# A change to a kernel

A Trainium2 kernel in raw Bass. Each change is traced through the code before it is run; then its result is given, and at the end why.

## The inputs

From the reference program:

~~~python
kernel_name = 'mk_conv_attn_hybrid_d2_conv_nhwc256_8cb289'
~~~

The reference program's inputs, by name, type and shape:

~~~text
x: float32 [8, 32, 32, 256]
L0_conv_conv_w: float32 [3, 3, 256, 192]
L0_conv_conv_b: float32 [192]
L0_conv_qkv_w: float32 [256, 192]
L0_conv_qkv_b: float32 [192]
L0_conv_attn_w: float32 [64, 64]
L0_conv_attn_b: float32 [64]
L0_conv_key_rel_w: float32 [63, 8]
L0_conv_key_rel_h: float32 [63, 8]
L1_attn_W_q: float32 [256, 128]
L1_attn_W_k: float32 [256, 128]
L1_attn_W_v: float32 [256, 128]
L1_attn_W_o: float32 [128, 256]
L1_attn_b_o: float32 [256]
L1_ffn_Wr: float32 [256, 8]
L1_ffn_br: float32 [8]
L1_ffn_W1: float32 [8, 256, 512]
L1_ffn_b1: float32 [8, 512]
L1_ffn_W2: float32 [8, 512, 256]
L1_ffn_b2: float32 [8, 256]
L1_ffn_gamma: float32 [256]
L1_ffn_beta: float32 [256]
~~~

## The kernel

This version passes the check below. Parts that the changes do not touch are left out, as marked.

~~~python
import concourse.bass as bass
from concourse import mybir
from contextlib import ExitStack
f32 = mybir.dt.float32
f32r = mybir.dt.float32r
ALU = mybir.AluOpType
ACT = mybir.ActivationFunctionType
AX = mybir.AxisListType
P = 128
B, H, W, C = 8, 32, 32, 256
TOK = H * W
TT = TOK // P
KC = C // P
NH, DH = 8, 8
DK = NH * DH
CONV_OUT = C - DK
TAPS = 9
HP, WP = H + 2, W + 2
HALF = TOK // 2
GROUPS = 2
HG = NH // GROUPS
REL = 2 * W - 1
GN_SIZE = 8
U = 128
E, F, TOPK = 8, 512, 2
FC = F // P
FIRST = B // 2
def bits(ap):
    return ap.bitcast(f32)
def make_identity(nc, pool, ident, made):
    nc.gpsimd.memset(ident, 0.0)
    pool.drain()
    nc.gpsimd.affine_select(out=ident, in_=ident, compare_op=ALU.not_equal, fill=1.0, base=0,
                            pattern=[[-1, P]], channel_multiplier=1).then_inc(made, 1)
def newton(nc, dve, rstd, var, tmp):
    nc.vector.tensor_tensor(tmp, rstd, rstd, ALU.mult)
    dve.drain()
    nc.vector.tensor_tensor(tmp, tmp, var, ALU.mult)
    dve.drain()
    nc.vector.tensor_scalar(tmp, tmp, -0.5, 1.5, ALU.mult, ALU.add)
# ... lines 41 to 47 stand in the diff
        ident = sb("c_ident", [P, P])
        gavg = sb("c_gavg", [P, P])
        fold = sb("c_fold", [P, DK])
        w_st = bits(hl[:]).rearrange("p a b n -> p (a b n)")[:, 0:KC * TAPS * CONV_OUT].rearrange(
            "p (k t o) -> p k t o", k=KC, t=TAPS)
# ... lines 53 to 71 left out
        st6 = sb("c_st6", [P, KC, 2, 6])
# ... lines 73 to 78 left out
        rstd = sb("c_rstd", [P, KC])
        tmp = sb("c_tmp", [P, KC])
# ... lines 81 to 84 left out
        vT = sb("c_vT", [P, TOK])
        va = sb("c_va", [P, TT, NH, 32])
        acc = [ctx.enter_context(nc.psum_tensor(f"c_acc{i}", [P, HALF], f32)) for i in range(4)]
        wide = [ctx.enter_context(nc.psum_tensor(f"c_wide{i}", [P, TOK], f32)) for i in range(2)]
        w_loaded, w_split, consts = sem("c_w_loaded"), sem("c_w_split"), sem("c_consts")
        w0_high, w0_split = [sem(f"c_w0_high{k}") for k in range(KC)], sem("c_w0_split")
        kr_loaded, rows_loaded, masks = sem("c_kr_loaded"), sem("c_rows_loaded"), sem("c_masks")
        x_loaded, x_turned, xT_ready = sem("c_x_loaded"), sem("c_x_turned"), sem("c_xT_ready")
# ... lines 93 to 102 left out
        UNITS = [("kq", 0), ("conv0", 0), ("kq", 1), ("conv0", 1), ("v", 0), ("conv1", 0), ("v", 1), ("conv1", 1)]
# ... lines 104 to 108 left out
        before = lambda b: FIRST * len(UNITS) + (b - FIRST) * len(UNITS_REL) if later(b) else b * len(UNITS)
# ... lines 110 to 128 left out
        with nc.Block() as block:
# ... lines 130 to 384 left out
            def _(pe):
                def turn(p, first=False):
# ... lines 387 to 437 left out
                def image(b, s, prefetch):
# ... lines 439 to 450 left out
                    for t in range(TT):
                        m = nc.tensor.matmul(wide[1][:, t * DK:(t + 1) * DK], vT[:, t * P:(t + 1) * P], fold[:],
                                             start=True, stop=True)
                    m.then_inc(va_turned, 1)
                for free in unit_read:
                    pe.sem_inc(free, 1)
                pe.sem_inc(va_turned, 1)
                pe.wait_ge(consts, 2)
                turn(0, first=True)
# ... lines 460 to 466 stand in the diff
    ROW_Q = 2 * W + H
    ROW_M = ROW_Q + 3 * DH
    with ExitStack() as ctx:
        sb = lambda name, shape, dt=f32: ctx.enter_context(nc.sbuf_tensor(name, shape, dt))
        sem = lambda name: ctx.enter_context(nc.semaphore(name))
        ident = sb("a_ident", [P, P])
        ones_hot = sb("a_ones_hot", [P, HALF])
        qf = [sb(f"a_qf{i}", [P, HG, 2, TOK], f32r) for i in range(BUFS - 1)]
        qf.append(q_all[:].rearrange("p (h a) n -> p h a n", a=2))
        kf = [sb(f"a_kf{i}", [P, HG, TOK], f32r) for i in range(BUFS - 1)]
# ... lines 477 to 482 left out
        max_loaded = [sem(f"a_max_loaded{h}") for h in range(HG)]
# ... lines 484 to 486 left out
        out_ready, out_stored = sem("a_out_s"), sem("a_out_stored")
# ... lines 488 to 503 left out
        def all_groups(eng, period):
            steps = (NG - 3) // BUFS
# ... lines 506 to 542 left out
        def first_pass_maxima(dve, n, whole, only=None):
# ... lines 544 to 562 left out
        def first_pass(pe, n, j, whole, s, half, va_after=0):
# ... lines 564 to 574 left out
        LAST = B - FIRST
        RELS = [(wh, g) for g in range(GROUPS) for wh in range(2)]
# ... lines 577 to 584 left out
        rel_stored = [sem(f"a_rel_stored{r}") for r in range(len(RELS))]
# ... lines 586 to 589 left out
        with (nc.sbuf_tensor("a_hl", [P, 2, LAST, TOK], f32r) as own_hl, nc.psum_tensor("a_rel0", [P, 4, LAST, W], f32) as r0,
              nc.psum_tensor("a_rel1", [P, 4, LAST, W], f32) as r1, nc.psum_tensor("a_rel2", [P, 4, LAST, W], f32) as r2,
              nc.psum_tensor("a_rel3", [P, 4, LAST, W], f32) as r3, nc.Block() as block):
# ... lines 593 to 595 left out
            def _(sp):
                load_queries(sp, 0, 0)
                sp.wait_ge(built[0], 1)
                load_keys(sp, 0, 0)
                sp.wait_ge(first_stored, 32 * len(RELS))
                load_queries(sp, 1, 1)
                sp.wait_ge(built[1], 1)
                load_keys(sp, 1, 1)
                for r, (wh, g) in enumerate(RELS):
                    sp.wait_ge(rel_lo, RU * (r + 1))
                    for part in range(2):
                        sp.dma_start(rel_d[FIRST:B, g, wh, part].rearrange("b p n -> p b n"), bits(hl[r % 2][:, part])).then_inc(rel_stored[r], 16)
                maxima(sp, 0, 0, True)
                for stored in rel_stored:
                    sp.wait_ge(stored, 32)
            @block.gpsimd
            def _(pool):
                nc.gpsimd.memset(ones_hot[:], 0.0)
                pool.drain()
                xs, ys = [[0, H // 2], [-1, W]], [[-1, H // 2], [0, W]]
                for base, pattern in ((ROW_W[0], xs), (ROW_W[1], xs), (ROW_H[0], ys), (ROW_H[1], ys), (ROW_M, [[0, HALF]])):
                    nc.gpsimd.affine_select(out=ones_hot[:], in_=ones_hot[:], compare_op=ALU.not_equal, fill=1.0, base=-base,
                                            pattern=pattern, channel_multiplier=1)
                    pool.drain()
                nc.gpsimd.sem_inc(made, 1)
                make_identity(nc, pool, ident[:], made)
            @block.scalar
            def _(act):
                for r, (wh, g) in enumerate(RELS):
                    if r == 1:
                        act.wait_ge(made, 1)
                        for h in range(HG):
                            last = nc.scalar.activation(kf[1][:, h].rearrange("p (a n) -> p a n", a=2), both_halves, ACT.Copy)
                        last.then_inc(built[1], 1)
                        act.wait_ge(first_stored, 32 * len(RELS))
                    elif r:
                        act.wait_ge(rel_stored[r - 2], 32)
                    for n in range(RU):
                        act.wait_ge(rel_done, r * RU + n + 1)
                        nc.scalar.activation(rel_target(hl[r % 2][:, 0], wh, n), rel_ps[n % BANKS][:], ACT.Copy).then_inc(rel_hi, 1)
            @block.vector
            def _(dve):
                dve.wait_ge(made, 1)
                for h in range(HG):
                    last = nc.vector.tensor_copy(kf[0][:, h].rearrange("p (a n) -> p a n", a=2), both_halves)
                last.then_inc(built[0], 1)
                for what, i, n in order:
                    if what == "rel":
                        dve.wait_ge(rel_hi, i * RU + n + 1)
                        wh = RELS[i][0]
                        nc.vector.tensor_tensor(rel_target(hl[i % 2][:, 1], wh, n), rel_ps[n % BANKS][:],
                                                rel_target(bits(hl[i % 2][:, 0]), wh, n), ALU.subtract).then_inc(rel_lo, 1)
                    elif what == "logits":
                        logits_max(dve, 0, n, 0, n)
                    else:
                        first_pass_maxima(dve, 0, True, i)
            @block.tensor
            def _(pe):
                for what, i, n in order:
                    if what == "rel":
# ... lines 656 to 658 left out
                        for j in range(4):
                            c = 4 * n + j
                            q = q_all[:, FIRST:B, c::W] if wh == 0 else q_all[:, FIRST:B, c * W:(c + 1) * W]
                            for k, bdp in enumerate((bd_hi, bd_lo)):
                                m = nc.tensor.matmul(rel_ps[n % BANKS][:, j], bdp[:, wh, g, HG * (W - 1 - c):HG * (2 * W - 1 - c)], q,
# ... lines 664 to 667 left out
                        pe.wait_ge(made, 2)
                        pe.wait_ge(loaded[0], 16 * (LOADS - 1))
                    for half in range(2):
                        if what == "logits":
                            logits(pe, 0, 0, n, 0, n, half)
# ... lines 673 to 678 stand in the diff
        st = [ctx.enter_context(nc.psum_tensor(f"a_st{i}", [P, HALF], f32)) for i in range(2)]
        pv = ctx.enter_context(nc.psum_tensor("a_pv", [P, TOK], f32))
        with nc.Block() as block:
            @block.sync
            def _(sp):
# ... lines 684 to 691 left out
                def load_v(n, j):
                    sp.dma_start(va[j][:].rearrange("p t h c -> p (t h c)"), va_d.rearrange("b g p c -> (b g) p c")[n]).then_inc(loaded[j], 16)
# ... lines 694 to 700 left out
                def store(n):
                    sp.wait_ge(out_ready, n * 2 + 4)
                    sp.dma_start(att_d.rearrange("b g p n -> (b g) p n")[n], out[:]).then_inc(out_stored, 16)
                sp.sem_inc(out_stored, 16)
                for n in range(BUFS - 1):
                    load_v(n, n)
                sp.dma_start(bits(kf[BUFS - 1][:]).rearrange("p h (a n) -> p (h a) n", a=2),
                             ones_hot[:].rearrange("p (a n) -> p a n", a=1).to_broadcast([P, 2 * HG, HALF])).then_inc(built[BUFS - 1], 16)
# ... lines 709 to 714 stand in the diff
                    cols = slice(half * HALF, (half + 1) * HALF)
                    act.wait_ge(pv_done, n * 2 * TT + 2 * TT + 3 + half)
                    if half == 0:
                        act.wait_ge(out_stored, n * 16 + 16)
                    nc.scalar.activation(out[:, cols], pv[:, cols], ACT.Copy).then_inc(out_ready, 1)
                def period(n, j, more, ahead):
                    for u in range(NS):
                        t, h, half = u // (2 * HG), u // 2 % HG, u % 2
                        act.wait_ge(st_done, n * NS + u + 1)
                        if h == half == 0:
                            act.wait_ge(pv_done, n * 2 * TT + 2 * t + 2)
                        nc.scalar.activation(probs[:, t % 2, h, half * HALF:(half + 1) * HALF], st[half][:], ACT.Exp
                                             ).then_inc(exp_done, 1)
                        if u in (3, 7) and not (isinstance(n, int) and n == 0):
                            copy_out(n - 1, u // 4)
                all_groups(act, period)
                for half in range(2):
                    copy_out(NG - 1, half)
            @block.vector
            def _(dve):
                def period(n, j, more, ahead):
                    if more:
                        first_pass_maxima(dve, n + 1, ahead)
                all_groups(dve, period)
            @block.tensor
            def _(pe):
# ... lines 741 to 748 left out
                def weighted(n, j, t, half):
# ... lines 750 to 753 left out
                    if t == 0:
                        pe.wait_ge(out_ready, n * 2 + half + 1)
# ... lines 756 to 773 left out
                                for half in range(2):
                                    first_pass(pe, n + 1, (j + 1) % BUFS, ahead, step, half)
                pe.sem_inc(exp_done, 2)
                pe.sem_inc(pv_done, 4)
                pe.sem_inc(out_ready, 2)
# ... lines 779 to 785 stand in the diff
        sem = lambda name: ctx.enter_context(nc.semaphore(name))
        QT = TT // 2
        ident = sb("b_ident", [P, P])
        wp = sb("b_wp", [P, GROUPS, DK])
        pb = sb("b_pb", [P, 1])
        w_st = sb("b_w_st", [P, KC, 3, U])
        w_hi, w_lo = sb("b_w_hi", [P, KC, 3, U], f32r), sb("b_w_lo", [P, KC, 3, U], f32r)
        wo = sb("b_wo", [P, C])
        bo = sb("b_bo", [P, C])
# ... lines 795 to 799 left out
        st6, mv = sb("b_st6", [P, QT, 6]), sb("b_mv", [P, QT, 2])
        var, rstd, tmp, shift = (sb(f"b_{n}", [P, 2, QT]) for n in ("var", "rstd", "tmp", "shift"))
# ... lines 802 to 813 left out
        t_sb = [sb(f"b_t{j}", [P, QT, C]) for j in range(2)]
# ... lines 815 to 821 left out
        consts, proj_loaded, w_loaded, w_split = sem("b_consts"), sem("b_proj_loaded"), sem("b_w_loaded"), sem("b_w_split")
# ... lines 823 to 829 left out
        var_ready, rstd_ready, shift_ready, u_ready, res_ready = (sem(f"b_{n}_s") for n in ("var", "rstd", "shift", "u", "res"))
# ... lines 831 to 876 left out
        half = lambda j: slice(j * HALF, (j + 1) * HALF)
# ... lines 878 to 880 left out
        by_tile = lambda ap: ap.rearrange("p (t c) -> p t c", t=2)
        by_chunk = lambda ap: ap.rearrange("p (c n) -> p c n", c=KC)
        with nc.Block() as block:
# ... lines 884 to 979 left out
            def _(pool):
                nc.gpsimd.memset(wp[:], 0.0).then_inc(consts, 1)
                make_identity(nc, pool, ident[:], consts)
                def run(steps):
                    for what, k, n, s in steps:
                        if what == "proj":
                            pool.wait_ge(att_loaded[k], n * (16 * (1 + GROUPS)) + 16 * (1 + GROUPS))
                            nc.gpsimd.tensor_tensor(att[k][:], att[k][:], rsb[k][:], ALU.mult).then_inc(norm_ready, 1)
                        if what == "apply":
                            x1 = xb[s][:, k * QT:(k + 1) * QT, :]
                            pool.wait_ge(u_ready, n * 2 + k + 1)
                            nc.gpsimd.tensor_tensor(x1, x1, u[:], ALU.add)
                            pool.drain()
                            pool.wait_ge(w_loaded, 16 * 5)
                            nc.gpsimd.tensor_tensor(x1, x1, bo_all, ALU.add).then_inc(res_ready, 1)
                bo_all = bo[:].rearrange("p (a c) -> p a c", a=1).to_broadcast([P, QT, C])
                all_images(pool, run)
# ... lines 997 to 1141 left out
            def _(pe):
                def run(steps):
                    for what, k, n, s in steps:
# ... lines 1145 to 1215 left out
                        elif what == "turn":
                            pe.wait_ge(v_ready, n * 2 + k // 2 + 1)
                            pe.wait_ge(c_read, n * NCS + c_at("turn", k) + 1)
                            for t in range(2):
                                for c in range(KC):
                                    m = nc.tensor.transpose(by_chunk(c_ps[:])[:, c, tile(t)], v2[:, (2 * k + t) % QT, tile(c)], ident[:])
                            m.then_inc(c_done, 1)
                pe.sem_inc(exp_done, 1)
                pe.sem_inc(pT_ready, 1)
                pe.sem_inc(o_read, 1)
                pe.sem_inc(a_read, 1)
                pe.sem_inc(b_read, 1)
                pe.sem_inc(c_read, 1)
# ... lines 1229 to 1235 stand in the diff
        sem = lambda name: ctx.enter_context(nc.semaphore(name))
        parts = sb("r2_parts", [P, B, KC, TT // 2])
        vm = sb("r2_vm", [P, KC, B])
        wr = sb("r2_wr", [P, KC, E])
        br = sb("r2_br", [B, E])
        ones = sb("r2_ones", [B, B])
        lg, rw, scale = sb("r2_lg", [B, E]), sb("r2_rw", [B, E]), sb("r2_scale", [B, E])
        nmax, total = sb("r2_nmax", [B, 1]), sb("r2_total", [B, 1])
        best, idx = sb("r2_best", [B, 8]), sb("r2_idx", [B, 8], mybir.dt.uint32)
        wts = sb("r2_wts", [B, TOPK])
# ... lines 1246 to 1250 left out
        with nc.Block() as block:
            @block.sync
            def _(sp):
                sp.dma_start(parts[:].rearrange("p b c f -> p b (c f)"), vsum_d.rearrange("b p c f -> p b (c f)")).then_inc(loaded, 16)
                sp.dma_start(wr[:], w_r.rearrange("(c p) e -> p c e", p=P)).then_inc(loaded, 16)
                sp.dma_start(br[:], b_r.rearrange("(a e) -> a e", a=1).to_broadcast([B, E])).then_inc(loaded, 16)
                sp.wait_ge(chosen, 1)
                sp.dma_start(wts_d, wts[:]).then_inc(stored, 16)
                sp.dma_start(idx_d, idx[:, 0:TOPK]).then_inc(stored, 16)
                sp.wait_ge(stored, 32)
            @block.scalar
            def _(act):
                for i, (out, in_) in enumerate(((rw, lg), (rw, lg), (wts, best[:, 0:TOPK]))):
                    act.wait_ge(max_ready, i + 1)
                    nc.scalar.activation(out[:], in_ if i == 2 else in_[:], ACT.Exp, bias=nmax[:], accum_out=total[:]
                                         ).then_inc(exp_ready, 1)
            @block.vector
            def _(dve):
# ... lines 1269 to 1295 left out
                softmax(wts[:], best[:, 0:TOPK], 2).then_inc(chosen, 1)
            @block.tensor
            def _(pe):
                pe.wait_ge(vm_ready, 1)
                for c in range(KC):
                    m = nc.tensor.matmul(logits[:], vm[:, c, :], wr[:, c, :], start=c == 0, stop=c == KC - 1)
                m.then_inc(logits_done, 1)
# ... lines 1303 to 1309 stand in the diff
        sem = lambda name: ctx.enter_context(nc.semaphore(name))
# ... lines 1311 to 1326 stand in the diff
        b2w = [sb(f"x_b2w{s}", [P, KC]) for s in range(2)]
        vT = [sb(f"x_vT{s}", [P, KC, TOK]) for s in range(2)]
# ... lines 1329 to 1351 stand in the diff
                steps.append(("hidden", k, b, s))
                if k >= LATE:
                    steps.append(("expert", k - LATE, b, s))
                elif before:
                    steps.append(("expert", UNITS - LATE + k, b - 1, 1 - s))
# ... lines 1357 to 1385 stand in the diff
                out_v = out.rearrange("b h w c -> b (h w) c").rearrange("b (t p) c -> b p t c", p=P)
                t_v = t_d.rearrange("b (t p) c -> b p t c", p=P)
                def load_tokens(n, s, first=False):
                    if not first:
                        sp.wait_ge(z_ready, n * 2)
                        sp.nop(nofuse=True)
                    sp.dma_start(vT[s][:], vT_d[n].rearrange("c p n -> p c n")).then_inc(v_loaded, 16)
                    sp.dma_start(wts[s][:], wts_d[n].rearrange("(a k) -> a k", a=1).to_broadcast([P, TOPK])).then_inc(small_loaded, 16)
                def load_experts(n, s, first=False):
                    sp.dma_start(idx[:], idx_d[n].rearrange("(a k) -> a k", a=1)).then_inc(idx_loaded, 16)
                    if first:
                        load_tokens(n, s, first)
                    sp.wait_ge(idx_loaded, n * 16 + 16)
# ... lines 1399 to 1411 stand in the diff
                        for k, e in enumerate(chosen):
                            sp.dma_start(b1_sb[s][:, k], b1[e].rearrange("(c p) -> p c", p=P)).then_inc(small_loaded, 16)
                            sp.dma_start(b2_sb[s][:, k], b2[e].rearrange("(c p) -> p c", p=P)).then_inc(small_loaded, 16)
                def load_t(n, j, first=False):
                    if not first:
                        sp.wait_ge(out_stored, n * 32 + j * 16)
                        sp.nop(nofuse=True)
                    sp.dma_start(t_sb[:], t_v[n, :, j * HT:(j + 1) * HT, :]).then_inc(t_loaded, 16)
                def store(n, j):
                    sp.wait_ge(out_ready, n * 2 + j + 2)
                    sp.nop(nofuse=True)
                    sp.dma_start(out_v[n, :, j * HT:(j + 1) * HT, :], t_sb[:]).then_inc(out_stored, 16)
# ... lines 1424 to 1432 left out
                load_t(0, 0, first=True)
                sp.dma_start(gam[:], gamma.rearrange("(a c) -> a c", a=1).to_broadcast([P, C])).then_inc(rows_loaded, 16)
                sp.dma_start(bet[:], beta.rearrange("(a c) -> a c", a=1).to_broadcast([P, C])).then_inc(rows_loaded, 16)
                image(0, 0, False, True)
                with sp.Fori(1, B - 2, 2) as b:
                    image(b, 1, True, True)
                    image(b + 1, 0, True, True)
                image(B - 1, 1, True, False)
                store(B - 1, 1)
# ... lines 1442 to 1463 stand in the diff
            def _(act):
                def run(steps):
                    for what, k, n, s in steps:
                        if what == "split":
# ... lines 1468 to 1540 stand in the diff
                def run(steps):
                    for what, k, n, s in steps:
# ... lines 1543 to 1588 stand in the diff
def build(nc, a, out):
    def scratch(name, shape, dt=f32):
        return nc.dram_tensor(name, shape, dt, kind="Internal").ap()
    mixT_d = scratch("mixT_d", (B, KC, P, TOK))
    kq_d = scratch("kq_d", (B, GROUPS, 2, 2, HG * DH, TOK))
    rel_d = scratch("rel_d", (B, GROUPS, 2, 2, P, TOK))
    va_d = scratch("va_d", (B, GROUPS, P, TT * HG * 32))
    att_d = scratch("att_d", (B, GROUPS, P, TOK))
    rsum_d = scratch("rsum_d", (B, GROUPS, HG, TOK))
    t_d = scratch("t_d", (B, TOK, C))
    vT_d = scratch("vT_d", (B, KC, P, TOK))
    vsum_d = scratch("vsum_d", (B, P, KC, TT // 2))
    wts_d, idx_d = scratch("wts_d", (B, TOPK)), scratch("idx_d", (B, TOPK), mybir.dt.uint32)
    with (nc.sbuf_tensor("shared", [P, 2, FIRST, TOK], f32r) as shared,
          nc.sbuf_tensor("q_all", [P, B, TOK], f32r) as q_all,
          nc.sbuf_tensor("bd_hi", [P, 2, GROUPS, REL * HG], f32r) as bd_hi,
          nc.sbuf_tensor("bd_lo", [P, 2, GROUPS, REL * HG], f32r) as bd_lo,
          nc.semaphore("rel_first_stored") as first_stored):
# ... lines 1607 to 1627 left out
~~~

## The check

Each version is built for the chip and then run in the instruction-level simulator with its race detector on. The run must end, and the outputs must be finite and agree with the reference within bounds. A version can fail by a data race, a semaphore race, a deadlock, NaN or inf, wrong values, a read of memory that it has not written, or a refusal by the build. The simulator fills memory that was never written with NaN and refuses most reads of bytes that still belong to an earlier tile.

## Change 1, to the kernel above

~~~diff
--- before.py
+++ after.py
@@ -41,7 +41,7 @@
     dve.drain()
     nc.vector.tensor_tensor(rstd, rstd, tmp, ALU.mult)
     dve.drain()
-def conv_phase(nc, x, conv_w, conv_b, qkv_w, qkv_b, rel_w, rel_h, q_all, bd_hi, bd_lo, hl, rel_stored, mixT_d, kq_d, rel_d, va_d):
+def convolutions(nc, x, conv_w, conv_b, qkv_w, qkv_b, rel_w, rel_h, q_all, bd_hi, bd_lo, hl, rel_stored, mixT_d, kq_d, rel_d, va_d):
     with ExitStack() as ctx:
         sb = lambda name, shape, dt=f32: ctx.enter_context(nc.sbuf_tensor(name, shape, dt))
         sem = lambda name: ctx.enter_context(nc.semaphore(name))
@@ -460,7 +460,7 @@
                 group_mean(0)
                 group_dev(0)
                 all_images(pe, image)
-def attention_phase(nc, q_all, bd_hi, bd_lo, shared, first_stored, kq_d, rel_d, va_d, att_d):
+def attention(nc, q_all, bd_hi, bd_lo, shared, first_stored, kq_d, rel_d, va_d, att_d, w1, w2, w_d):
     NG = B * GROUPS
     BUFS = 3
     ROW_W, ROW_H = (0, W), (2 * W, 2 * W + H // 2)
@@ -673,6 +673,9 @@
                         else:
                             first_pass(pe, 0, 0, True, i, half, va_after=16)
         kf.append(sb(f"a_kf{BUFS - 1}", [P, HG, TOK], f32r))
+        w_st = sb("a_w_st", [P, F])
+        w_hi, w_lo = bd_hi[:].rearrange("p w g n -> p (w g n)")[:, 0:F], bd_lo[:].rearrange("p w g n -> p (w g n)")[:, 0:F]
+        w_loaded, w_split, w_stored = sem("a_w_loaded"), sem("a_w_split"), sem("a_w_stored")
         va = [sb(f"a_va{i}", [P, TT, HG, 32]) for i in range(BUFS)]
         probs = bits(shared[:])
         out = sb("a_out", [P, TOK])
@@ -709,6 +712,29 @@
                 all_groups(sp, period)
                 store(NG - 1)
                 sp.wait_ge(out_stored, 16 * (NG + 1))
+            @block.gpsimd
+            def _(pool):
+                w1_v = w1.rearrange("e (c p) f -> e c p f", p=P)
+                w2_v = w2.rearrange("e (h c p) d -> e h p c d", h=2, p=P)
+                for e in range(E):
+                    for i in range(4):
+                        n = 4 * e + i
+                        if n:
+                            pool.wait_ge(w_split, n)
+                        if i < 2:
+                            pool.dma_start(w_st[:], w1_v[e, i]).then_inc(w_loaded, 16)
+                        else:
+                            pool.dma_start(w_st[:].rearrange("p (c d) -> p c d", c=2), w2_v[e, i - 2]).then_inc(w_loaded, 16)
+                        pool.wait_ge(w_loaded, 16 * (n + 1))
+                        if n:
+                            pool.wait_ge(w_stored, 32 * n)
+                        nc.gpsimd.tensor_copy(w_hi, w_st[:])
+                        pool.drain()
+                        nc.gpsimd.tensor_tensor(w_lo, w_st[:], bits(w_hi), ALU.subtract).then_inc(w_split, 1)
+                        pool.wait_ge(w_split, n + 1)
+                        for part, buf in enumerate((w_hi, w_lo)):
+                            pool.dma_start(w_d[e, :, i, part], bits(buf)).then_inc(w_stored, 16)
+                pool.wait_ge(w_stored, 32 * 4 * E)
             @block.scalar
             def _(act):
                 def copy_out(n, half):
@@ -779,7 +805,7 @@
                 all_groups(pe, period)
                 for half in range(2):
                     weighted(NG - 1, (NG - 1) % BUFS, TT - 1, half)
-def self_attention_phase(nc, x, attn_w, attn_b, w_q, w_k, w_v, w_o, b_o, mixT_d, att_d, rsum_d, t_d, vT_d, vsum_d):
+def self_attention(nc, x, attn_w, attn_b, w_q, w_k, w_v, w_o, b_o, mixT_d, att_d, rsum_d, t_d, vT_d, vsum_d):
     with ExitStack() as ctx:
         sb = lambda name, shape, dt=f32: ctx.enter_context(nc.sbuf_tensor(name, shape, dt))
         ps = lambda name, n: ctx.enter_context(nc.psum_tensor(name, [P, n], f32))
@@ -1229,7 +1255,7 @@
                 pe.wait_ge(consts, 2)
                 pe.wait_ge(proj_loaded, 16 * (NH + 1))
                 all_images(pe, run)
-def router_phase(nc, w_r, b_r, vsum_d, wts_d, idx_d):
+def router(nc, w_r, b_r, vsum_d, wts_d, idx_d):
     CAPACITY = float(-(-B * TOK * 5 // (4 * E)))
     with ExitStack() as ctx:
         sb = lambda name, shape, dt=f32: ctx.enter_context(nc.sbuf_tensor(name, shape, dt))
@@ -1303,7 +1329,7 @@
                 pe.wait_ge(made, 1)
                 pe.wait_ge(rw_ready, 1)
                 nc.tensor.matmul(loads[:], ones[:], rw[:], start=True, stop=True).then_inc(loads_done, 1)
-def expert_phase(nc, w1, b1, w2, b2, gamma, beta, t_d, vT_d, wts_d, idx_d, out):
+def experts(nc, b1, b2, gamma, beta, t_d, vT_d, wts_d, idx_d, w_d, out):
     with ExitStack() as ctx:
         sb = lambda name, shape, dt=f32: ctx.enter_context(nc.sbuf_tensor(name, shape, dt))
         ps = lambda name, n: ctx.enter_context(nc.psum_tensor(name, [P, n], f32))
@@ -1311,16 +1337,13 @@
         HT = TT // 2
         UNITS = 2 * TOPK * FC
         LATE = 3
-        NW = 2 * TOPK
         HB = 4
+        GB = 3
         ident = sb("x_ident", [P, P])
         gam, bet = sb("x_gam", [P, C]), sb("x_bet", [P, C])
+        power = sb("x_power", [P, HT])
         idx = sb("x_idx", [1, TOPK], mybir.dt.uint32)
-        w1_st, w2_st = sb("x_w1_st", [P, TOPK, KC, F]), sb("x_w2_st", [P, TOPK, FC, C])
-        w1_hi = [sb(f"x_w1_hi{s}", [P, TOPK, KC, F], f32r) for s in range(2)]
-        w1_lo = [sb(f"x_w1_lo{s}", [P, TOPK, KC, F], f32r) for s in range(2)]
-        w2_hi = [sb(f"x_w2_hi{s}", [P, TOPK, FC, C], f32r) for s in range(2)]
-        w2_lo = [sb(f"x_w2_lo{s}", [P, TOPK, FC, C], f32r) for s in range(2)]
+        w = [sb(f"x_w{s}", [P, TOPK, 4, 2, F], f32r) for s in range(2)]
         b1_sb = [sb(f"x_b1{s}", [P, TOPK, FC]) for s in range(2)]
         b2_sb = [sb(f"x_b2{s}", [P, TOPK, KC]) for s in range(2)]
         wts = [sb(f"x_wts{s}", [P, TOPK]) for s in range(2)]
@@ -1329,23 +1352,24 @@
         v_hi = [sb(f"x_v_hi{s}", [P, KC, TOK], f32r) for s in range(2)]
         v_lo = [sb(f"x_v_lo{s}", [P, KC, TOK], f32r) for s in range(2)]
         t_sb = sb("x_t", [P, HT, C])
-        hid = [sb(f"x_hid{i}", [P, HALF]) for i in range(2)]
+        hid = [sb(f"x_hid{i}", [P, HALF]) for i in range(GB)]
         h_hi = [sb(f"x_h_hi{i}", [P, HALF], f32r) for i in range(HB)]
         h_lo = [sb(f"x_h_lo{i}", [P, HALF], f32r) for i in range(HB)]
         z = sb("x_z", [P, KC, HALF])
         zt = sb("x_zt", [P, HT, C])
         st6, mv = sb("x_st6", [P, HT, 6]), sb("x_mv", [P, HT, 2])
-        var, rstd, tmp = sb("x_var", [P, HT]), sb("x_rstd", [P, HT]), sb("x_tmp", [P, HT])
+        var, rstd, shift = sb("x_var", [P, HT]), sb("x_rstd", [P, HT]), sb("x_shift", [P, HT])
         h_ps = [ps(f"x_h_ps{i}", HALF) for i in range(2)]
         y_ps = [[ps(f"x_y_ps{j}{c}", HALF) for c in range(KC)] for j in range(2)]
         z_ps = [ps(f"x_z_ps{i}", 2 * C) for i in range(2)]
         consts, idx_loaded, small_loaded, v_loaded = (sem(f"x_{n}") for n in ("consts", "idx_l", "small_l", "v_l"))
-        w_loaded = [sem(f"x_w_loaded{i}") for i in range(NW)]
+        w_loaded = [[sem(f"x_w_loaded{s}{i}") for i in range(2 * TOPK)] for s in range(2)]
         rows_loaded, t_loaded = sem("x_rows_l"), sem("x_t_l")
-        whi_ready, w_split, vhi_ready, v_split = sem("x_whi_s"), sem("x_w_split"), sem("x_vhi_s"), sem("x_v_split")
-        h_done, hid_ready, h_split, y_done = sem("x_h_done"), sem("x_hid_s"), sem("x_h_split"), sem("x_y_done")
-        z_ready, turned, zt_ready = sem("x_z_s"), sem("x_turned"), sem("x_zt_s")
-        var_ready, rstd_ready, normed_ready, out_ready, out_stored = (sem(f"x_{n}") for n in ("var_s", "rstd_s", "normed_s", "out_s", "out_stored"))
+        vhi_ready, v_split = sem("x_vhi_s"), sem("x_v_split")
+        h_done, hid_ready, hhi_ready, h_split, y_done = (sem(f"x_{n}") for n in ("h_done", "hid_s", "hhi_s", "h_split", "y_done"))
+        z_ready, turned, power_ready = sem("x_z_s"), sem("x_turned"), sem("x_power_s")
+        var_ready, rstd_ready, shift_ready, normed_ready, out_ready, out_stored = (
+            sem(f"x_{n}") for n in ("var_s", "rstd_s", "shift_s", "normed_s", "out_s", "out_stored"))
         def period(b, s, before, after):
             steps = []
             for k in range(UNITS):
@@ -1357,29 +1381,26 @@
                 j = k // (UNITS // 2)
                 if before or j:
                     n, q = (b, s) if j else (b - 1, 1 - s)
-                    what = {LATE - 1: "sum", LATE + 1: "turn", LATE + 2: "stats", LATE + 3: "rsqrt", LATE + 4: "norm"}.get(k % (UNITS // 2))
+                    what = {LATE - 1: "sum", LATE: "turn", LATE + 1: "stats", LATE + 2: "shift", LATE + 3: "norm", LATE + 4: "final"}.get(k % (UNITS // 2))
                     if what:
                         steps.append((what, 1 - j, n, q))
-                if k == UNITS - 4 and after:
-                    steps.append(("split", 0, b + 1, 1 - s))
-                if 0 <= k - UNITS // 2 < NW and after:
-                    steps.append(("weights", k - UNITS // 2, b + 1, 1 - s))
+                if k >= UNITS - 4 and k < UNITS - 4 + KC and after:
+                    steps.append(("split", k - UNITS + 4, b + 1, 1 - s))
             return steps
         def all_images(eng, run):
-            run([("split", 0, 0, 0)] + [("weights", i, 0, 0) for i in range(NW)])
+            run([("split", c, 0, 0) for c in range(KC)])
             run(period(0, 0, False, True))
             with eng.Fori(1, B - 1, 2) as b:
                 run(period(b, 1, True, True))
                 run(period(b + 1, 0, True, True))
             run(period(B - 1, 1, True, False))
             run([("expert", UNITS - LATE + k, B - 1, 1) for k in range(LATE)])
-            run([(what, 1, B - 1, 1) for what in ("sum", "turn", "stats", "rsqrt", "norm")])
+            run([(what, 1, B - 1, 1) for what in ("sum", "turn", "stats", "shift", "norm", "final")])
         half = lambda j: slice(j * HALF, (j + 1) * HALF)
         tile = lambda t: slice(t * P, (t + 1) * P)
-        def weight(i, s):
-            k, second = i // 2, i % 2
-            return [w[:, k] for w in ((w2_st, w2_hi[s], w2_lo[s]) if second else (w1_st, w1_hi[s], w1_lo[s]))]
         unit = lambda k: (k // (UNITS // 2), k // FC % TOPK, k % FC)
+        by_tile = lambda i: z_ps[i // 2][:, i % 2 * C:(i % 2 + 1) * C]
+        SMALL = 16 * (2 * TOPK + 1)
         with nc.Block() as block:
             @block.sync
             def _(sp):
@@ -1399,13 +1420,14 @@
                     sp.nop(nofuse=True)
                     chosen = [sp.value_load(idx[0:1, k:k + 1], min_val=0, max_val=E - 1) for k in range(TOPK)]
                     if not first:
-                        sp.wait_ge(w_split, n * NW)
+                        sp.wait_ge(y_done, n * UNITS - UNITS + HB)
                         sp.nop(nofuse=True)
                     for k, e in enumerate(chosen):
-                        sp.dma_start(w1_st[:, k], w1[e].rearrange("(c p) f -> p c f", p=P)).then_inc(w_loaded[2 * k], 16)
-                        sp.dma_start(w2_st[:, k], w2[e].rearrange("(c p) d -> p c d", p=P)).then_inc(w_loaded[2 * k + 1], 16)
+                        for second in range(2):
+                            sp.dma_start(bits(w[s][:, k, 2 * second:2 * second + 2]), w_d[e, :, 2 * second:2 * second + 2]
+                                         ).then_inc(w_loaded[s][2 * k + second], 16)
                     if not first:
-                        sp.wait_ge(small_loaded, n * (16 * (2 * TOPK + 1)))
+                        sp.wait_ge(small_loaded, n * SMALL)
                         sp.nop(nofuse=True)
                         load_tokens(n, s)
                     with nc.allow_non_contiguous_dma(reason="biases of an expert, a word per partition"):
@@ -1442,22 +1464,12 @@
                 sp.wait_ge(out_stored, 32 * B)
             @block.gpsimd
             def _(pool):
-                wide = lambda row: row[:].rearrange("p (a c) -> p a c", a=1).to_broadcast([P, HT, C])
                 def run(steps):
                     for what, k, n, s in steps:
-                        if what == "weights":
-                            pool.wait_ge(whi_ready, n * NW + k + 1)
-                            st, hi, lo = weight(k, s)
-                            nc.gpsimd.tensor_tensor(lo, st, bits(hi), ALU.subtract).then_inc(w_split, 1)
-                        if what == "norm":
-                            pool.wait_ge(rows_loaded, 32)
-                            pool.wait_ge(normed_ready, n * 2 + k + 1)
-                            nc.gpsimd.tensor_tensor(zt[:], zt[:], wide(gam), ALU.mult)
-                            pool.drain()
-                            nc.gpsimd.tensor_tensor(zt[:], zt[:], wide(bet), ALU.add)
-                            pool.drain()
-                            pool.wait_ge(t_loaded, n * 32 + k * 16 + 16)
-                            nc.gpsimd.tensor_tensor(t_sb[:], t_sb[:], zt[:], ALU.add).then_inc(out_ready, 1)
+                        if what == "shift":
+                            pool.wait_ge(var_ready, n * 2 + k + 1)
+                            nc.gpsimd.tensor_tensor(rstd[:], var[:], power[:], ALU.pow).then_inc(rstd_ready, 1)
+                nc.gpsimd.memset(power[:], -0.5)
                 make_identity(nc, pool, ident[:], consts)
                 all_images(pool, run)
             @block.scalar
@@ -1468,73 +1480,71 @@
                             act.wait_ge(v_loaded, n * 16 + 16)
                             if not (isinstance(n, int) and n == 0):
                                 act.wait_ge(y_done, n * UNITS - UNITS + HB)
-                            nc.scalar.activation(v_hi[s][:], vT[s][:], ACT.Copy).then_inc(vhi_ready, 1)
-                        if what == "weights":
-                            act.wait_ge(w_loaded[k], n * 16 + 16)
-                            st, hi, lo = weight(k, s)
-                            nc.scalar.activation(hi, st, ACT.Copy).then_inc(whi_ready, 1)
+                            nc.scalar.activation(v_hi[s][:, k], vT[s][:, k], ACT.Copy).then_inc(vhi_ready, 1)
                         if what == "hidden":
                             j, e, f = unit(k)
                             act.wait_ge(h_done, n * UNITS + k + 1)
                             act.wait_ge(h_split, n * UNITS + k + 1)
                             if k == 0:
-                                act.wait_ge(small_loaded, n * (16 * (2 * TOPK + 1)) + 16 * (2 * TOPK + 1))
-                            nc.scalar.activation(hid[k % 2][:], h_ps[k % 2][:], ACT.Gelu, bias=b1_sb[s][:, e, f:f + 1]
+                                act.wait_ge(small_loaded, n * SMALL + SMALL)
+                            nc.scalar.activation(hid[k % GB][:], h_ps[k % 2][:], ACT.Gelu, bias=b1_sb[s][:, e, f:f + 1]
                                                  ).then_inc(hid_ready, 1)
-                        if what == "turn":
-                            for i in range(2):
-                                act.wait_ge(turned, n * 4 + k * 2 + i + 1)
-                                if i == 0:
-                                    act.wait_ge(out_ready, n * 2 + k + 1)
-                                nc.scalar.activation(zt[:, 2 * i:2 * i + 2, :], z_ps[i][:].rearrange("p (t c) -> p t c", t=2),
-                                                     ACT.Copy).then_inc(zt_ready, 1)
-                        if what == "rsqrt":
-                            nc.scalar.preload_act_table_set("natural_log_exp_and_others")
-                            act.wait_ge(var_ready, n * 2 + k + 1)
-                            nc.scalar.activation(rstd[:], var[:], ACT.Ln)
                             act.drain()
-                            nc.scalar.activation(rstd[:], rstd[:], ACT.Exp, scale=-0.5).then_inc(rstd_ready, 1)
+                            act.wait_ge(y_done, n * UNITS + k + 1)
+                            nc.scalar.activation(h_hi[k % HB][:], hid[k % GB][:], ACT.Copy, scale=wts[s][:, e:e + 1]).then_inc(hhi_ready, 1)
+                        if what == "norm":
+                            act.wait_ge(shift_ready, n * 2 + k + 1)
+                            act.wait_ge(out_ready, n * 2 + k + 1)
+                            for i in range(HT):
+                                last = nc.scalar.activation(zt[:, i, :], by_tile(i), ACT.Identity, bias=shift[:, i:i + 1], scale=rstd[:, i:i + 1])
+                            last.then_inc(normed_ready, 1)
                 all_images(act, run)
             @block.vector
             def _(dve):
+                row = lambda r: r[:].rearrange("p (a c) -> p a c", a=1).to_broadcast([P, HT, C])
                 def run(steps):
                     for what, k, n, s in steps:
                         if what == "split":
-                            dve.wait_ge(vhi_ready, n + 1)
-                            nc.vector.tensor_tensor(v_lo[s][:], vT[s][:], bits(v_hi[s][:]), ALU.subtract).then_inc(v_split, 1)
-                            dve.wait_ge(small_loaded, n * (16 * (2 * TOPK + 1)) + 16 * (2 * TOPK + 1))
-                            nc.vector.tensor_scalar(b2w[s][:], b2_sb[s][:, 0], wts[s][:, 0:1], None, ALU.mult)
-                            dve.drain()
-                            nc.vector.scalar_tensor_tensor(b2w[s][:], b2_sb[s][:, 1], wts[s][:, 1:2], b2w[s][:], ALU.mult, ALU.add)
+                            dve.wait_ge(vhi_ready, n * KC + k + 1)
+                            nc.vector.tensor_tensor(v_lo[s][:, k], vT[s][:, k], bits(v_hi[s][:, k]), ALU.subtract).then_inc(v_split, 1)
+                            if k == 0:
+                                dve.wait_ge(small_loaded, n * SMALL + SMALL)
+                                nc.vector.tensor_scalar(b2w[s][:], b2_sb[s][:, 0], wts[s][:, 0:1], None, ALU.mult)
+                                dve.drain()
+                                nc.vector.scalar_tensor_tensor(b2w[s][:], b2_sb[s][:, 1], wts[s][:, 1:2], b2w[s][:], ALU.mult, ALU.add)
                         if what == "hidden":
                             j, e, f = unit(k)
-                            dve.wait_ge(hid_ready, n * UNITS + k + 3)
-                            dve.wait_ge(y_done, n * UNITS + k + 1)
-                            nc.vector.tensor_scalar(h_hi[k % HB][:], hid[k % 2][:], wts[s][:, e:e + 1], None, ALU.mult)
-                            dve.drain()
-                            nc.vector.scalar_tensor_tensor(h_lo[k % HB][:], hid[k % 2][:], wts[s][:, e:e + 1], bits(h_hi[k % HB][:]),
+                            dve.wait_ge(hhi_ready, n * UNITS + k + 1)
+                            nc.vector.scalar_tensor_tensor(h_lo[k % HB][:], hid[k % GB][:], wts[s][:, e:e + 1], bits(h_hi[k % HB][:]),
                                                            ALU.mult, ALU.subtract).then_inc(h_split, 1)
                         if what == "sum":
                             dve.wait_ge(y_done, n * UNITS + (k + 1) * (UNITS // 2) + HB)
+                            dve.wait_ge(turned, n * 2 + k)
                             for c in range(KC):
                                 last = nc.vector.scalar_tensor_tensor(z[:, c, :], y_ps[k][c][:], b2w[s][:, c:c + 1], vT[s][:, c, half(k)],
                                                                       ALU.add, ALU.add)
                             last.then_inc(z_ready, 1)
                         if what == "stats":
-                            dve.wait_ge(zt_ready, n * 4 + k * 2 + 4)
+                            dve.wait_ge(turned, n * 2 + k + 1)
                             for i in range(HT):
-                                nc.vector.bn_stats(st6[:, i, :], zt[:, i, :])
+                                nc.vector.bn_stats(st6[:, i, :], by_tile(i))
                             dve.drain()
                             for i in range(HT):
                                 nc.vector.bn_aggr(mv[:, i, :], st6[:, i, :])
                             dve.drain()
                             nc.vector.tensor_scalar(var[:], mv[:, :, 1], 1e-5, None, ALU.add).then_inc(var_ready, 1)
+                        if what == "shift":
+                            dve.wait_ge(rstd_ready, n * 2 + k + 1)
+                            nc.vector.scalar_tensor_tensor(shift[:], mv[:, :, 0], -1.0, rstd[:], ALU.mult, ALU.mult).then_inc(shift_ready, 1)
                         if what == "norm":
-                            dve.wait_ge(rstd_ready, n * 2 + k + 1)
-                            newton(nc, dve, rstd[:], var[:], tmp[:])
-                            for i in range(HT):
-                                last = nc.vector.tensor_scalar(zt[:, i, :], zt[:, i, :], mv[:, i, 0:1], rstd[:, i:i + 1], ALU.subtract, ALU.mult)
-                            last.then_inc(normed_ready, 1)
+                            dve.wait_ge(rows_loaded, 32)
+                            dve.wait_ge(t_loaded, n * 32 + k * 16 + 16)
+                            nc.vector.tensor_tensor(t_sb[:], t_sb[:], row(bet), ALU.add)
+                        if what == "final":
+                            dve.wait_ge(normed_ready, n * 2 + k + 1)
+                            nc.vector.tensor_tensor(zt[:], zt[:], row(gam), ALU.mult)
+                            dve.drain()
+                            nc.vector.tensor_tensor(t_sb[:], t_sb[:], zt[:], ALU.add).then_inc(out_ready, 1)
                 all_images(dve, run)
             @block.tensor
             def _(pe):
@@ -1543,46 +1553,68 @@
                         if what == "hidden":
                             j, e, f = unit(k)
                             if k == 0:
-                                pe.wait_ge(v_split, n + 1)
+                                pe.wait_ge(v_split, n * KC + KC)
                             if j == f == 0:
-                                pe.wait_ge(w_split, n * NW + 2 * e + 1)
+                                pe.wait_ge(w_loaded[s][2 * e], (n - s) * 8 + 16)
                             pe.wait_ge(hid_ready, n * UNITS + k + 1)
                             i = 0
                             for c in range(KC):
-                                for w, v in ((w1_hi, v_hi), (w1_hi, v_lo), (w1_lo, v_hi)):
-                                    m = nc.tensor.matmul(h_ps[k % 2][:], w[s][:, e, c, tile(f)], v[s][:, c, half(j)],
+                                for part, v in ((0, v_hi), (0, v_lo), (1, v_hi)):
+                                    m = nc.tensor.matmul(h_ps[k % 2][:], w[s][:, e, c, part, tile(f)], v[s][:, c, half(j)],
                                                          start=i == 0, stop=i == 3 * KC - 1)
                                     i += 1
                             m.then_inc(h_done, 1)
                         if what == "expert":
                             j, e, f = unit(k)
-                            pe.wait_ge(h_split, n * UNITS + k + 3)
+                            pe.wait_ge(h_split, n * UNITS + k + 4)
                             if j == f == 0:
-                                pe.wait_ge(w_split, n * NW + 2 * e + 2)
+                                pe.wait_ge(w_loaded[s][2 * e + 1], (n - s) * 8 + 16)
                             if k % (UNITS // 2) == 0:
                                 pe.wait_ge(z_ready, n * 2 + j + 1)
                             first, last = e + f == 0, e == TOPK - 1 and f == FC - 1
                             for c in range(KC):
-                                for i, (w, h) in enumerate(((w2_hi, h_hi), (w2_hi, h_lo), (w2_lo, h_hi))):
-                                    m = nc.tensor.matmul(y_ps[j][c][:], w[s][:, e, f, tile(c)], h[k % HB][:],
-                                                         start=first and i == 0, stop=last and i == 2)
+                                for i, (part, h) in enumerate(((0, h_hi), (0, h_lo), (1, h_hi))):
+                                    m = nc.tensor.matmul(y_ps[j][c][:], w[s][:, e, 2 + f // 2, part, f % 2 * C + c * P:f % 2 * C + (c + 1) * P],
+                                                         h[k % HB][:], start=first and i == 0, stop=last and i == 2)
                             m.then_inc(y_done, 1)
                         if what == "turn":
                             pe.wait_ge(z_ready, n * 2 + k + 3)
-                            for i in range(2):
-                                pe.wait_ge(zt_ready, n * 4 + k * 2 + i + 1)
-                                for t in range(2):
-                                    for c in range(KC):
-                                        m = nc.tensor.transpose(z_ps[i][:, t * C + c * P:t * C + (c + 1) * P], z[:, c, tile(2 * i + t)], ident[:])
-                                m.then_inc(turned, 1)
+                            pe.wait_ge(normed_ready, n * 2 + k)
+                            for i in range(HT):
+                                for c in range(KC):
+                                    m = nc.tensor.transpose(by_tile(i)[:, tile(c)], z[:, c, tile(i)], ident[:])
+                            m.then_inc(turned, 1)
                 pe.sem_inc(hid_ready, 2)
-                pe.sem_inc(h_split, 2)
+                pe.sem_inc(h_split, GB)
                 pe.sem_inc(y_done, HB)
                 pe.sem_inc(z_ready, 2)
-                pe.sem_inc(zt_ready, 2)
                 pe.sem_inc(out_ready, 1)
                 pe.wait_ge(consts, 1)
                 all_images(pe, run)
+_operands = {}
+def conv_phase(nc, *operands):
+    _operands["conv"] = operands
+def attention_phase(nc, *operands):
+    _operands["attention"] = operands
+def self_attention_phase(nc, *operands):
+    _operands["self_attention"] = operands
+def router_phase(nc, *operands):
+    _operands["router"] = operands
+def expert_phase(nc, w1, b1, w2, b2, gamma, beta, t_d, vT_d, wts_d, idx_d, out):
+    x, conv_w, conv_b, qkv_w, qkv_b, rel_w, rel_h = _operands["conv"][:7]
+    mixT_d, kq_d, rel_d, va_d = _operands["conv"][12:]
+    att_d = _operands["attention"][8]
+    w_d = nc.dram_tensor("w_d", (E, P, 4, 2, F), f32, kind="Internal").ap()
+    with (nc.sbuf_tensor("p_shared", [P, 2, FIRST, TOK], f32r) as shared,
+          nc.sbuf_tensor("p_q_all", [P, B, TOK], f32r) as q_all,
+          nc.sbuf_tensor("p_bd_hi", [P, 2, GROUPS, REL * HG], f32r) as bd_hi,
+          nc.sbuf_tensor("p_bd_lo", [P, 2, GROUPS, REL * HG], f32r) as bd_lo,
+          nc.semaphore("p_first_stored") as first_stored):
+        convolutions(nc, x, conv_w, conv_b, qkv_w, qkv_b, rel_w, rel_h, q_all, bd_hi, bd_lo, shared, first_stored, mixT_d, kq_d, rel_d, va_d)
+        attention(nc, q_all, bd_hi, bd_lo, shared, first_stored, kq_d, rel_d, va_d, att_d, w1, w2, w_d)
+    self_attention(nc, *_operands["self_attention"])
+    router(nc, *_operands["router"])
+    experts(nc, b1, b2, gamma, beta, t_d, vT_d, wts_d, idx_d, w_d, out)
 _INS = ["x"] + ["L0_conv_" + n for n in ("conv_w", "conv_b", "qkv_w", "qkv_b", "attn_w", "attn_b", "key_rel_w", "key_rel_h")] + \
     ["L1_attn_" + n for n in ("W_q", "W_k", "W_v", "W_o", "b_o")] + \
     ["L1_ffn_" + n for n in ("Wr", "br", "W1", "b1", "W2", "b2", "gamma", "beta")]
~~~

### Trace

1. The hunks in order.
 - `conv_phase`, `attention_phase`, `self_attention_phase`, `router_phase` and `expert_phase` get new names. `attention` also takes `w1, w2, w_d`.
 - `attention` gains `w_st` [P,512], the views `w_hi`/`w_lo` over `bd_hi`/`bd_lo`, three semaphores and a gpsimd program that writes `w_d`.
 - `experts`: the staging and hi/lo weight buffers become `w[s]`; `power` and `shift` appear; `hid` has 3 slots; `w_loaded` is per slot.
 - Period and steps: split per chunk; "weights" and "rsqrt" gone; "shift" and "final" added.
 - SP: the wait before the weight loads becomes `y_done`.
 - Pool: only the pow. ACT: h_hi and the normalisation. DVE: h_lo, stats from PSUM, final. PE: new indices and waits.
 - Stubs record the operands, and everything runs from `expert_phase`.

2. Stubs. `_operands["conv"][:7]` gives x to rel_h; items 7 to 11 are q_all, bd_hi, bd_lo, hl, rel_stored; `[12:]` gives mixT_d, kq_d, rel_d, va_d. Attention's item 8 is att_d. These match the old signatures. The calls in `build` are left out.

3. Space in attention's second block, in bytes: shared 32768, q_all 32768, bd 8064, ident 512, ones_hot 2048, qf 65536, kf 49152, w_st 2048, va 12288, out 4096, in total 209280. The Trainium skill's SBUF page gives about 208 KiB, so about 3,500 remain for the tensors on left-out lines. The sum is close but does not exceed the limit on the printed lines. In experts, the 80 KiB of weight staging and hi/lo buffers become 64 KiB.

4. Pool program in attention. bd holds 2*2*252 = 1008 words, enough for 512, and its printed readers are in the earlier Block. At n = 0 it loads, waits 16, copies, drains, subtracts, waits `w_split` 1 and stores two DMAs. At n = 1 the load waits `w_split` 1, so w_st is free, and the copy waits `w_stored` 32, both stores. At n = 31 it waits 992, and the end waits 1024. Each wait covers everything in flight, so no partial count can pass it. All operands are SBUF and no DMA casts.

5. Layout. `w2_v[e, h]` is [p, c, d] with f-chunk 2h+c; PE reads `2 + f // 2` and `f % 2 * C + c * P`. At f = 3, c = 1 that is block 3, columns 384 to 511, which is right. The w1 chunks are blocks 0 and 1. Each `w` DMA moves [P,2,2,512] on both sides.

6. `w_loaded[s][i]` targets `(n - s) * 8 + 16`: n = 0 and 1 give 16, n = 2 and 3 give 32, n = 7 gives 64. Each slot receives 16 per image. A reload waits `y_done >= n*16 - 16 + 4`, which with 4 preset means all experts of image n-2 are done. The slots are guarded.

7. Hidden chain. Gelu k waits `h_split >= 16n+k+1` with 3 preset, so split k-3 is done and hid[k%3] is free. The Copy waits `y_done >= 16n+k+1` with 4 preset, so expert k-4 is done and h_hi[k%4] is free. `act.drain()` separates Gelu from Copy. DVE waits `hhi_ready`, so h_lo inherits the same guard. Expert k waits `h_split` 16n+k+4, meaning split k is done. Hidden k on PE needs Gelu k-2, which frees h_ps[k%2]. No cycle: expert k-4 is issued with hidden k-1.

8. Normalisation. sum at k%8 = 2, turn 3, stats 4, shift 5, norm 6, final 7. The turn waits `normed_ready >= 2n+k`, so the last ACT read of z_ps is over, and DVE's bn_stats preceded that through shift_ready. Sum waits `turned >= 2n+k` before overwriting z. Var, rstd and shift are rewritten only after the next `turned`, which follows the previous norm. `power` is set by a memset ahead of the drain in make_identity. ACT and DVE read z_ps in sequence, so no bank is shared at one time. Whether GpSimd accepts ALU.pow, the Trainium skill does not say.

9. t_sb. DVE adds bet after `t_loaded`; final adds zt after a drain; store waits `out_ready` 2n+j+2 with 1 preset. Does DVE block SP here? The norm of (b-1,1) at k = 6 needs load_t(b-1,1), which follows store(b-1,0), whose final came at k = 15 one period earlier. It closes.

10. The removed wait deserves its own look. Formerly `sp.wait_ge(w_split, n * NW)` stood in load_experts. At n = 1 it needed 4, all of image 0's weight splits. Those followed ACT's "weights" copies, which came after ACT's "split" with `act.wait_ge(v_loaded, n * 16 + 16)`. So the old wait also proved that image 0's vT load had landed before image 1's was issued.

11. What holds that order now? For n = 1 the new wait is `y_done >= 16 - 16 + 4` = 4, met by `pe.sem_inc(y_done, HB)` alone. Then `small_loaded >= 80` covers wts and the biases of image 0. Then load_tokens(1) waits `z_ready >= 2`, met by `pe.sem_inc(z_ready, 2)` alone. It issues vT[1] with `.then_inc(v_loaded, 16)`, on the same semaphore as vT[0].

12. Could a left-out line in `image` order them? Store(0,0) waits out_ready 2, met by the final at k = 15 of period 0, while ACT's split of image 1 at k = 12 needs load_tokens(1). So load_experts(1) cannot sit behind that store. The printed lines before image 0 wait for no consumer of vT[0]; `idx_loaded` covers only idx.

13. Does the small_loaded wait order the vT load because wts and the biases sit behind it on the same queue? The DMA page of the Trainium skill says completion is not FIFO per issuing engine and that two DMAs in flight on one semaphore can fill each other's count. If that holds here, vT[1]'s increments could help reach ACT's `v_loaded >= 16` for image 0 while vT[0] is still landing.

14. Later trips: at n = 2 the wait is y_done 20, all 16 experts of image 0. Experts 13 to 15 are issued after hidden 0 to 2 of image 1, and hidden 0 waits `v_split >= 4`, which follows v_loaded 32. So only the first handover is open.

15. Weighing. Layout, slot rotation, PSUM hand-offs and the weight conversion close. SBUF space and pow are unproven but show no fault. The likely finding is that v_loaded takes unordered increments from images 0 and 1 against the wait of 16, since the presets satisfy every new guard at n = 1. The vT buffers differ, so the shared count is what fails first: a semaphore race is forecast.

Verdict before the run: it fails with a semaphore race (chance of passing: 27 in 100).

### Result

The version failed with a data race.

~~~text
RaceCondition: Single-core race (core 0)
WRITE(x_hid0) without proper synchronization with prior op READ(x_hid0) which is DVE instruction #1690, but this WRITE is only synchronized with DVE instructions through #1687.
Prior Instruction I-14049 : DVE TensorScalarPtr wait:S[x_hhi_s]>=16 out=[dt.float32r@x_h_lo3_set:[[512, 128], [1, 512]]] in=[dt.float32@x_hid0_set:[[512, 128], [1, 512]], dt.float32@x_wts0_set+1:[[2, 128], [1, 1]], dt.float32@x_h_hi3_set:[[512, 128], [1, 512]]] op0=AluOpType.mult reverse0=False op1=AluOpType.subtract reverse1=False apply_transpose=False is_tensor_scalar_addr=False is_scalar_tensor_tensor=True is_tensor_tensor_scan=False negate_second_output=False  update:S[x_h_split]++1
Current Instruction I-13539 : ACT Activation wait:S[x_small_l]>=R[Activation_tmp_13536] out=[dt.float32@x_hid0_set:[[512, 128], [1, 512]]] in=[dt.float32@x_h_ps0_set:[[512, 128], [1, 512]], dt.float32@x_b11_set:[[8, 128], [1, 1]], 1, 0] func=ActivationFunctionType.Gelu  update:S[x_hid_s]++1
~~~

## Trying a fix

The prior operation is DVE's `h_lo` of image 0, unit 15: its wait is `x_hhi_s>=16`, it writes `x_h_lo3`, and it reads `x_hid0` since 15 % 3 = 0. The current one is ACT's Gelu with `x_b11` and the `x_small_l` wait: image 1, unit 0, also `x_hid0`. Its `h_split >= 17`, with 3 preset, proves 14 splits, up to unit 13, matching DVE #1687. `GB = 3` set this off: slots restart at each image and 3 does not divide 16; step 7 missed that. A repair needs `GB` to divide `UNITS`. `GB = 4` keeps the deeper rotation, and expert k must then wait for `k + GB + 1`. `HB` and the `h_ps` pair divide 16. The open vT handover of steps 10 to 14 is closed too, by an SP wait on `v_loaded`.

~~~diff
--- before.py
+++ after.py
@@ -1339,5 +1339,5 @@
         LATE = 3
         HB = 4
-        GB = 3
+        GB = 4
         ident = sb("x_ident", [P, P])
         gam, bet = sb("x_gam", [P, C]), sb("x_bet", [P, C])
@@ -1409,4 +1409,6 @@
                 def load_tokens(n, s, first=False):
                     if not first:
+                        sp.wait_ge(v_loaded, n * 16)
+                        sp.nop(nofuse=True)
                         sp.wait_ge(z_ready, n * 2)
                         sp.nop(nofuse=True)
@@ -1567,5 +1569,5 @@
                         if what == "expert":
                             j, e, f = unit(k)
-                            pe.wait_ge(h_split, n * UNITS + k + 4)
+                            pe.wait_ge(h_split, n * UNITS + k + GB + 1)
                             if j == f == 0:
                                 pe.wait_ge(w_loaded[s][2 * e + 1], (n - s) * 8 + 16)
~~~

With 4 preset, Gelu at count 16n+k proves split 16n+k-4, the last user of its slot, across images as well. Expert k still waits for split k. The fourth `hid` adds 2048 bytes, well under the 16 KiB that the new weight layout saved. The added `v_loaded` wait needs only loads already issued, so it cannot deadlock. The remaining risk is a later fault that stopping at image 1 hid, in the loop or the final steps. Chance of passing: 80 in 100.

The patched version passed the check.

The run confirms that `GB = 4`, with the matching expert wait, cures the fault; the patched version was not run on a chip. The `v_loaded` wait adds order that no run shows to be needed. Two sentences of the try need correction. The message does not show that DVE #1687 is the `h_lo` of unit 13: DVE's split of image 1 at step 13 comes after that `h_lo`, and the Gelu is ordered behind it too, through `v_split` and `h_done`. And a repair does not strictly need `GB` to divide `UNITS`: a slot index that runs on across images, or larger wait counts after the restart, would also serve. Calling that handover "open" is a guess, which this run did not test alone. The printed code shows no further ring to mend.

## Why change 1 failed

A ring indexed by a restarting k, guarded by a wait that lags by just the ring's depth, needs a depth that divides `UNITS`, 2 * 2 * 4; the code decides this. Before the change `hid[k % 2]` with a preset of 2 met it. The `h_done` route does not reach unit 15 either: PE's last expert before that hidden is 12, and its `v_split` wait covers only the splits that DVE issues at steps 12 and 13. A chip can be harmed: the Trainium skill's overview orders engines only by semaphores, so `h_lo` could subtract the old `h_hi` from a new Gelu.

The trace in hindsight. Step 7 went wrong: "split k-3 is done and hid[k%3] is free." It treated k as a running count. Taking k = 15 and then k = 0 of the next image would have shown one slot for both. The h_ps and h_hi checks survive because 2 and 4 divide 16. Step 15 carried the error on when it counted "slot rotation" among the things that close.

Steps 11 to 13 and 15 put first a `v_loaded` race. The failing run stopped on another race, and the patched version adds a wait there, so neither run shows that race. The place of `load_experts` inside `image` is not printed, so the waits that "at n = 1" pass on presets were not shown to make the load early. Step 13's rule on shared counts is the skill's own, but whether a chip meets it here is unsettled. Step 14's "only the first handover is open" therefore went beyond the evidence.

To carry over. When a ring index restarts with each outer iteration while its semaphore count runs on, check that the ring's depth divides the inner count or that the waits after the restart cover the slot's last user, and run the last inner steps against the first of the next iteration.
